# A change to a kernel

A Trainium2 kernel in raw Bass. Each change is traced through the code before it is run; then its result is given, and at the end why.

## The inputs

From the reference program:

~~~python
kernel_name = 'mk_lm_tower_d1_tok_ids768_r4_e2d473'
~~~

The reference program's inputs, by name, type and shape:

~~~text
x: int32 [16, 256]
L0_tok_emb: float32 [8000, 192]
L0_tok_Wq: float32 [192, 768]
L0_tok_bq: float32 [768]
L0_tok_Wk: float32 [192, 768]
L0_tok_bk: float32 [768]
L0_tok_Wv: float32 [192, 768]
L0_tok_bv: float32 [768]
L0_tok_Wo: float32 [768, 192]
L0_tok_bo: float32 [192]
L0_tok_W1: float32 [192, 768]
L0_tok_b1: float32 [768]
L0_tok_W2: float32 [768, 192]
L0_tok_b2: float32 [192]
L0_tok_ln1_w: float32 [256, 192]
L0_tok_ln1_b: float32 [256, 192]
L0_tok_ln2_w: float32 [256, 192]
L0_tok_ln2_b: float32 [256, 192]
L0_attn_Wq: float32 [192, 192]
L0_attn_bq: float32 [192]
L0_attn_Wk: float32 [192, 192]
L0_attn_bk: float32 [192]
L0_attn_Wv: float32 [192, 192]
L0_attn_bv: float32 [192]
L0_attn_Wpk: float32 [192, 192]
L0_attn_bpk: float32 [192]
L0_attn_Wpv: float32 [192, 192]
L0_attn_bpv: float32 [192]
L0_ffn_ln1_g: float32 [192]
L0_ffn_ln1_b: float32 [192]
L0_ffn_qkv_w: float32 [192, 576]
L0_ffn_qkv_b: float32 [576]
L0_ffn_proj_w: float32 [192, 192]
L0_ffn_proj_b: float32 [192]
L0_ffn_ln2_g: float32 [192]
L0_ffn_ln2_b: float32 [192]
L0_ffn_gate_w: float32 [192, 8]
L0_ffn_w1: float32 [8, 192, 768]
L0_ffn_b1: float32 [8, 768]
L0_ffn_w2: float32 [8, 768, 192]
L0_ffn_b2: float32 [8, 192]
~~~

## The kernel

This version passes the check below. Parts that the changes do not touch are left out, as marked.

~~~python
import concourse.bass as bass
from concourse import mybir
from contextlib import ExitStack
P = 128
B, S, D, H = 16, 256, 192, 768
V = 8000
C = 96
CK = (C, C + 1)
NT = S // P
HC = H // P
HEADS, HD = 12, 16
NJ = 3
NE = 8
CHUNK = 32
SLOTS = (0, 1)
ROUNDS = B // len(SLOTS)
STEP = 256
REG = B * S + STEP
MAX_STEPS = 2 * B * S // STEP + NE
MASKED = -1.0e30
TAKEN = -3.0e38
TAKEN_BELOW = -1.0e38
LN_EPS = 1e-5
CONSTS = {"ident": 128, "ones": 128, "mean": 128, "before": 128, "pos": 384, "mask": 384, "seq": 384,
          "phrase": 256, "real": 2, "expert": 8, "region": 8, "row": 1, "power": 4}
PE_STEPS = ["yT", "q1", "v1", "s1", "p1T", "a1", "stat1", "y1T", "f", "stat2",
            "hT", "ph", "q2", "q3", "v2", "pv", "phr", "s2", "wT", "sum",
            "xT", "qk0", "qk1", "qk2", "v3",
            "S0", "m0", "St0", "o0", "S1", "m1", "St1", "o1", "S2", "m2", "St2", "o2",
            "proj", "x2T", "logit", "rank"]
ACT_STEPS = ["yT", "v1", "p1", "y1T", "gelu", "hT", "v2", "pv", "e2", "wT",
             "xT", "qk1", "v3", "P0", "P1", "P2", "x2T", "eg"]
POOL_STEPS = ["idx", "r1", "r2", "r3", "r4", "r5", "base"]
DVE_STEPS = ["y", "q1", "max1", "p1T", "rr", "R1", "bs1", "mv1", "sq1", "st1", "nv1", "ve1", "z1", "y1",
             "R2", "bs2", "mv2", "sq2", "st2", "nv2", "ve2", "z2", "y2",
             "bs3", "mv3", "ve3", "h", "ph", "q2", "prod", "sc", "t1", "nm", "mr1", "t2", "mr2", "sel", "w",
             "den", "rden", "real", "u", "hn", "bs4", "mv4", "ve4", "x3", "qk0", "qk2",
             "max_0", "qm_0", "sh_0", "rc_0", "on_0", "max_1", "qm_1", "sh_1", "rc_1", "on_1",
             "max_2", "qm_2", "sh_2", "rc_2", "on_2",
             "xx", "bs5", "mv5", "ve5", "x2", "lg", "top", "ix", "ixf", "oh", "cnt", "dg",
             "pos", "run", "pick", "slotf", "slot", "slots", "g1a", "g1", "g2"]
EARLY = ["y", "yT", "q1", "s1", "p1T", "a1", "stat1", "y1", "y1T", "f", "stat2", "y2", "h", "h_ph", "q2", "s2",
         "w", "sum", "x3"]
LATE = ["xT", "qk", "S0", "m0", "St0", "o0", "S1", "m1", "St1", "o1", "S2", "m2", "St2", "o2",
        "proj", "x2", "x2T", "logit", "rank"]
TURNS = [x for pair in zip(LATE, EARLY) for x in pair]
class At:
    def __init__(self, names):
        self.names, self.next = names, {s: 0 for s in SLOTS}
    def step(self, s, name):
        assert self.names[self.next[s] % len(self.names)] == name, (name, self.names[self.next[s] % len(self.names)])
        self.next[s] += 1
        return 1
    def after(self, n, name):
        return n * len(self.names) + (self.names.index(name) + 1)
def block_kernel(nc, A, out):
    f32, i32, u32 = mybir.dt.float32, mybir.dt.int32, mybir.dt.uint32
    ACT = mybir.ActivationFunctionType
    ALU = mybir.AluOpType
    AX = mybir.AxisListType
    ctx = ExitStack()
    with ctx:
        def sb(name, shape, dt=f32):
            return ctx.enter_context(nc.sbuf_tensor(name, shape, dt))
        def two(name, shape, dt=f32):
            return [sb(f"{name}_{s}", shape, dt) for s in SLOTS]
        def sem(name):
            return ctx.enter_context(nc.semaphore(name))
        const = sb("const", [P, sum(CONSTS.values())])
        K, at = {}, 0
# ... lines 71 to 85 left out
        m_qk1, m_qk2, m_qpk = (sb(f"m_{x}", [C + 1, 2, D + 1]) for x in ("qk1", "qk2", "qpk"))
# ... lines 87 to 89 left out
        w_v3 = sb("w_v3", [C + 1, 2, D])
# ... lines 91 to 96 left out
        place = sb("place", [P, B, 2 * NT])
        place_t, place_s = sb("place_t", [P, B * 2 * NT]), sb("place_s", [P, B * 2 * NT])
        slot_of = sb("slot_of", [P, B, 2 * NT], u32)
        running = sb("running", [P, NE])
        emb = two("emb", [P, NT, D])
        idx = two("idx", [P, NT], i32)
        y, z, y2, h, hn, x3, x2, g_f = (two(x, [P, NT * D]) for x in ("y", "z", "y2", "h", "hn", "x3", "x2", "g_f"))
        xT = two("xT", [C + 1, 2, S])
        phT = two("phT", [C + 1, 2, S])
        qT = two("qT", [C + 1, 2, S])
        pr = two("pr", [C + 1, 2, S])
        vv, pv = two("vv", [P, NT, D]), two("pv", [P, NT, D])
        pP, pT = two("pP", [P, NT, S]), two("pT", [P, NT, S])
        sc, sr = two("sc", [P, 384]), two("sr", [P, 384])
        qk = two("qk", [P, NJ, 2, S])
        vx = two("vx", [P, NT, HEADS, 32])
        prob = two("prob", [P, 4, NT, S])
        mb = two("mb", [P, NT, P])
        sh = two("sh", [P, S])
        on = two("on", [P, NJ, S])
        sm = two("sm", [P, 96])
        top = two("top", [P, 2 * NT, 8])
        ix = two("ix", [P, NT, 8], u32)
# ... lines 120 to 125 left out
        ps = [ctx.enter_context(nc.psum_tensor(f"ps{s}", [P, 4, 512], f32)) for s in SLOTS]
        dram_x = nc.dram_tensor("expert_rows", [NE * REG, D], f32, kind="Internal").ap()
        dram_y = nc.dram_tensor("expert_results", [MAX_STEPS * STEP, D], f32, kind="Internal").ap()
        zeros = sb("zeros", [P, D])
        pad = sb("pad", [P, 2 * NE], u32)
        table = sb("table", [P, 4 * NE])
        steps_of = sb("steps_of", [P, 2 * NE], i32)
        ex, eT, eh, ey = h[0], xT[0], prob[0], y[0]
        eh = prob[0][:].rearrange("p i t n -> p (i t) n")
        back = [prob[1][:].rearrange("p i t n -> p (i t n)")[:, s * 4 * D:(s + 1) * 4 * D].rearrange("p (k d) -> p k d", d=D)
                for s in SLOTS]
        final = z
        def small(s, at, n=1):
            return sm[s][:, at:at + n]
        loaded = sem("weights_loaded")
        consts_loaded = sem("consts_loaded")
# ... lines 142 to 145 left out
        pe_done = [sem(f"pe_done_{s}") for s in SLOTS]
        act_done = [sem(f"act_done_{s}") for s in SLOTS]
# ... lines 148 to 150 left out
        scattered = [sem(f"scattered_{s}") for s in SLOTS]
        stored = sem("stored")
        dve_passed, pool_passed, pe_passed = sem("dve_passed"), sem("pool_passed"), sem("pe_passed")
# ... lines 154 to 164 left out
        final_free = [sem(f"final_free_{s}") for s in SLOTS]
        def each_step(eng, body, first=None):
            eng.wait_ge(ranked, 1)
            with eng.Fori(0, NE // 2) as pair:
                for par in range(2):
                    e = pair * 2 + par
                    count = eng.value_load(steps_of[0:1, bass.ds(e, 1)], min_val=1, max_val=B * S // STEP)
                    before = eng.value_load(steps_of[0:1, bass.ds(e + NE, 1)], min_val=0, max_val=MAX_STEPS - 1)
                    if first is not None:
                        first(par, e, before)
                    with eng.Fori(0, count) as t:
                        body(par, e, t, before + t)
        def total_steps(eng):
            return (eng.value_load(steps_of[0:1, NE - 1:NE], min_val=1, max_val=B * S // STEP)
                    + eng.value_load(steps_of[0:1, 2 * NE - 1:2 * NE], min_val=0, max_val=MAX_STEPS - 1))
        def staggered(eng, chain, now):
            running_chain, stage = {}, {}
            def half(late, early, n_late, n_early):
                if late is not None:
                    now[late] = n_late
                if early is not None:
                    now[early] = n_early
                    running_chain[early] = chain(early)
                    stage[early] = next(running_chain[early])
                for name in TURNS:
                    s = late if name in LATE else early
                    if s is not None and stage[s] == name:
                        stage[s] = next(running_chain[s], None)
            half(None, 0, None, 0)
            with eng.Fori(0, ROUNDS - 1) as n:
                half(0, 1, n, n)
                half(1, 0, n, n + 1)
            half(0, 1, ROUNDS - 1, ROUNDS - 1)
            half(1, None, ROUNDS - 1, None)
        pe_at, act_at, dve_at, pool_at = At(PE_STEPS), At(ACT_STEPS), At(DVE_STEPS), At(POOL_STEPS)
# ... lines 200 to 225 left out
            def load_rows(par, e, t, g):
                sp.wait_ge(x_turned, g + 1)
                sp.dma_start(ex[:].rearrange("p (t d) -> p t d", d=D),
                             dram_x[bass.ds(e * REG + t * STEP, STEP), :].rearrange("(t p) d -> p t d", p=P)).then_inc(x_loaded, 16)
# ... lines 230 to 246 left out
        def products(lhsT, rhs, n_chunks, width):
            for half in range(2):
                for k in range(n_chunks):
                    last = nc.tensor.matmul(ps[0][0:C + 1, half, 0:width],
                                            lhsT[:, k, half * C:half * C + C + 1], rhs[:, k, 0:width],
                                            start=(k == 0), stop=(k == n_chunks - 1))
            return last
# ... lines 254 to 256 left out
        def _(pe):
# ... lines 258 to 267 left out
            def transposes(s, src, bank):
                v = src[s][:].rearrange("p (t d) -> p t d", d=D)
                for c in range(2):
                    for t in range(NT):
                        last = nc.tensor.transpose(ps[s][0:C, bank, c * S + t * P:c * S + (t + 1) * P],
                                                   v[:, t, c * C:(c + 1) * C], ident)
                return last
            def project_T(s, w, act, bank):
                for m in range(2):
                    for c in range(2):
                        last = nc.tensor.matmul(ps[s][0:C + 1, bank, m * S:(m + 1) * S],
                                                w[0:CK[c], c, m * C:m * C + C + 1], act[s][0:CK[c], c, :],
                                                start=(c == 0), stop=(c == 1))
                return last
            def project(s, w, act, bank, rows=CK, width=D):
                for t in range(NT):
                    for c in range(2):
                        last = nc.tensor.matmul(ps[s][:, bank, t * width:(t + 1) * width],
                                                act[s][0:rows[c], c, t * P:(t + 1) * P], w[0:rows[c], c, :],
                                                start=(c == 0), stop=(c == 1))
                return last
            now = {}
            def dve(s, name):
                pe.wait_ge(dve_done[s], dve_at.after(now[s], name))
            def act(s, name):
                pe.wait_ge(act_done[s], act_at.after(now[s], name))
            def chain(s):
# ... lines 295 to 324 left out
                nc.tensor.matmul(ps[s][:, 2, 0:2], K["mean"], small(s, 8, 2), start=True,
                                 stop=True).then_inc(pe_done[s], pe_at.step(s, "stat1"))
                yield "y1T"
                dve(s, "y1")
                transposes(s, y, 0).then_inc(pe_done[s], pe_at.step(s, "y1T"))
                yield "f"
                act(s, "y1T")
                project(s, m_ff, xT, 3).then_inc(pe_done[s], pe_at.step(s, "f"))
                yield "stat2"
                dve(s, "sq2")
                nc.tensor.matmul(ps[s][:, 2, 0:2], K["mean"], small(s, 8, 2), start=True,
                                 stop=True).then_inc(pe_done[s], pe_at.step(s, "stat2"))
                yield "h"
                dve(s, "h")
# ... lines 339 to 346 left out
                act(s, "hT")
                project_T(s, m_qk2, xT, 2).then_inc(pe_done[s], pe_at.step(s, "q2"))
                project_T(s, m_qpk, xT, 3).then_inc(pe_done[s], pe_at.step(s, "q3"))
                project(s, w_v2, xT, 0).then_inc(pe_done[s], pe_at.step(s, "v2"))
                dve(s, "ph")
                project(s, w_pv, phT, 1).then_inc(pe_done[s], pe_at.step(s, "pv"))
                yield "s2"
                dve(s, "prod")
# ... lines 355 to 375 left out
                last.then_inc(pe_done[s], pe_at.step(s, "sum"))
                yield "xT"
                dve(s, "x3")
                transposes(s, h, 0).then_inc(pe_done[s], pe_at.step(s, "xT"))
                yield "qk"
                act(s, "xT")
                for j in range(NJ):
                    for r in range(2):
                        for c in range(2):
                            last = nc.tensor.matmul(ps[s][:, 1 + j, r * S:(r + 1) * S],
                                                    w_qk[0:CK[c], c, (2 * j + r) * P:(2 * j + r + 1) * P],
                                                    xT[s][0:CK[c], c, :], start=(c == 0), stop=(c == 1))
                    last.then_inc(pe_done[s], pe_at.step(s, f"qk{j}"))
                project(s, w_v3, xT, 0).then_inc(pe_done[s], pe_at.step(s, "v3"))
                for j in range(NJ):
                    yield f"S{j}"
                    if j == 0:
                        dve(s, "qk2")
                        act(s, "v3")
                    else:
                        dve(s, f"on_{j - 1}")
                    for t in range(NT):
                        for i in range(4):
                            q = slice(32 * i, 32 * i + 32)
                            last = nc.tensor.matmul(ps[s][:, i, t * S:(t + 1) * S], qk[s][q, j, 0, t * P:(t + 1) * P],
                                                    qk[s][q, j, 1, :], start=True, stop=True)
                    last.then_inc(pe_done[s], pe_at.step(s, f"S{j}"))
                    yield f"m{j}"
                    dve(s, f"max_{j}")
                    for t in range(NT):
                        last = nc.tensor.transpose(ps[s][:, 0, t * P:(t + 1) * P], mb[s][:, t, :], ident)
                    last.then_inc(pe_done[s], pe_at.step(s, f"m{j}"))
                    yield f"St{j}"
                    dve(s, f"qm_{j}")
                    for t in range(NT):
                        for i in range(4):
                            q = slice(32 * i, 32 * i + 32)
                            last = nc.tensor.matmul(ps[s][:, i, t * S:(t + 1) * S], qk[s][q, j, 1, t * P:(t + 1) * P],
                                                    qk[s][q, j, 0, :], start=True, stop=True)
                    last.then_inc(pe_done[s], pe_at.step(s, f"St{j}"))
                    yield f"o{j}"
                    act(s, f"P{j}")
                    for t in range(NT):
                        for i in range(4):
                            last = nc.tensor.matmul(ps[s][32 * i:32 * i + 32, 0, 0:S], vx[s][:, t, 4 * j + i, :],
                                                    prob[s][:, i, t, :], start=(t == 0), stop=(t == NT - 1))
                    last.then_inc(pe_done[s], pe_at.step(s, f"o{j}"))
                yield "proj"
                dve(s, "on_2")
                for t in range(NT):
                    for j in range(NJ):
                        last = nc.tensor.matmul(ps[s][:, 1, t * D:(t + 1) * D], on[s][:, j, t * P:(t + 1) * P],
# ... lines 428 to 430 left out
                dve(s, "x2")
                transposes(s, x2, 0).then_inc(pe_done[s], pe_at.step(s, "x2T"))
                yield "logit"
                act(s, "x2T")
                project(s, w_gate, xT, 2, rows=(C, C), width=NE).then_inc(pe_done[s], pe_at.step(s, "logit"))
                yield "rank"
                dve(s, "cnt")
                r = ps[s][:, 3, 0:3 * NE]
                nc.tensor.matmul(r[:, 0:NE], K["before"], cnt[s][:, 0, :], start=True, stop=True)
                nc.tensor.matmul(r[:, NE:2 * NE], K["before"], cnt[s][:, 1, :], start=True, stop=False)
                nc.tensor.matmul(r[:, NE:2 * NE], K["ones"], cnt[s][:, 0, :], start=False, stop=True)
                nc.tensor.matmul(r[:, 2 * NE:3 * NE], K["ones"], cnt[s][:, 0, :], start=True, stop=False)
                nc.tensor.matmul(r[:, 2 * NE:3 * NE], K["ones"], cnt[s][:, 1, :], start=False,
                                 stop=True).then_inc(pe_done[s], pe_at.step(s, "rank"))
            staggered(pe, chain, now)
            pe.sem_inc(x_turned, 1)
            rows = ex[:].rearrange("p (t d) -> p t d", d=D)
            def turn():
                for c in range(2):
                    for t in range(NT):
                        last = nc.tensor.transpose(ps[1][0:C, 2, c * S + t * P:c * S + (t + 1) * P],
                                                   rows[:, t, c * C:(c + 1) * C], ident)
                last.then_inc(x_turned, 1)
            pe.wait_ge(x_loaded, 16)
            turn()
            def weights(par, e, g):
                pe.wait_ge(e_loaded, e * 64 + 64)
                pe.sem_inc(pe_passed, 1)
            def step(par, e, t, g):
                def up(k):
                    w = e_w1[par][0:C, :].rearrange("p (c n) -> p c n", c=2)
                    for c in range(2):
                        last = nc.tensor.matmul(ps[0][:, k % 4, 0:STEP], w[:, c, k * P:(k + 1) * P], eT[0:C, c, :],
                                                start=(c == 0), stop=(c == 1))
                    last.then_inc(h_psum, 1)
                def down(k):
                    pe.wait_ge(h_ready, g * HC + (k + 1))
                    w = e_w2[par].rearrange("p (c n) -> p c n", c=HC)
                    for t_ in range(NT):
                        last = nc.tensor.matmul(ps[1][:, t_, 0:D], eh[:, k, t_ * P:(t_ + 1) * P], w[:, k, :],
                                                start=(k == 0), stop=(k == HC - 1))
                    return last
                pe.wait_ge(xT_ready, g + 1)
                up(0)
                for k in range(1, HC):
                    up(k)
                    if k == 1:
                        pe.wait_ge(y_ready, g + 1)
                    down(k - 1)
                pe.wait_ge(x_loaded, g * 16 + 32)
                turn()
                down(HC - 1).then_inc(y_psum, 1)
            each_step(pe, step, weights)
        @block.scalar
        def _(act):
            act.wait_ge(loaded, n_loaded)
            now = {}
            def pe(s, name):
                act.wait_ge(pe_done[s], pe_at.after(now[s], name))
            def dve(s, name):
                act.wait_ge(dve_done[s], dve_at.after(now[s], name))
            def copy_T(s, name):
                pe(s, name)
                nc.scalar.copy(xT[s][0:C, :, :], ps[s][0:C, 0, :]).then_inc(act_done[s], act_at.step(s, name))
            def affine_T(s, name, which):
                pe(s, name)
                for c in range(2):
                    last = nc.scalar.activation(xT[s][0:C, c, :], ps[s][0:C, 0, c * S:(c + 1) * S], ACT.Identity,
                                                bias=affine[:, c, which + 1:which + 2], scale=affine[:, c, which:which + 1])
                last.then_inc(act_done[s], act_at.step(s, name))
            def chain(s):
                yield "yT"
                copy_T(s, "yT")
                yield "q1"
                pe(s, "v1")
                nc.scalar.copy(vv[s][:], ps[s][:, 2, 0:NT * D]).then_inc(act_done[s], act_at.step(s, "v1"))
                yield "s1"
                dve(s, "max1")
                for t in range(NT):
                    last = nc.scalar.activation(pP[s][:, t, :], ps[s][:, 3, t * S:(t + 1) * S], ACT.Exp,
                                                bias=small(s, t), accum_out=small(s, 2 + t))
                last.then_inc(act_done[s], act_at.step(s, "p1"))
                yield "y1T"
                copy_T(s, "y1T")
                yield "f"
                pe(s, "f")
                nc.scalar.activation(g_f[s][:], ps[s][:, 3, 0:NT * D], ACT.Gelu).then_inc(
                    act_done[s], act_at.step(s, "gelu"))
                yield "h"
                copy_T(s, "hT")
                yield "q2"
                pe(s, "v2")
                nc.scalar.copy(vv[s][:], ps[s][:, 0, 0:NT * D]).then_inc(act_done[s], act_at.step(s, "v2"))
                pe(s, "pv")
                nc.scalar.copy(pv[s][:], ps[s][:, 1, 0:NT * D]).then_inc(act_done[s], act_at.step(s, "pv"))
                yield "s2"
                dve(s, "nm")
# ... lines 528 to 532 left out
                yield "w"
                pe(s, "wT")
                nc.scalar.copy(sr[s][:], ps[s][:, 3, 0:3 * P]).then_inc(act_done[s], act_at.step(s, "wT"))
                yield "xT"
                affine_T(s, "xT", 0)
                yield "qk"
                pe(s, "qk1")
                nc.scalar.copy(qk[s][:, 1, :, :], ps[s][:, 2, :]).then_inc(act_done[s], act_at.step(s, "qk1"))
                pe(s, "v3")
                nc.scalar.copy(vx[s][:, :, :, 0:HD],
                               ps[s][:, 0, 0:NT * D].rearrange("p (t h d) -> p t h d", t=NT, h=HEADS)).then_inc(
                    act_done[s], act_at.step(s, "v3"))
                for j in range(NJ):
                    yield f"St{j}"
                    pe(s, f"St{j}")
                    nc.scalar.activation(prob[s][:].rearrange("p i t n -> p (i t n)"),
                                         ps[s][:].rearrange("p i n -> p (i n)"), ACT.Exp, scale=HD ** -0.5).then_inc(
                        act_done[s], act_at.step(s, f"P{j}"))
                yield "x2T"
                affine_T(s, "x2T", 2)
                yield "logit"
                dve(s, "dg")
# ... lines 555 to 557 left out
            def weights(par, e, g):
                act.wait_ge(e_loaded, e * 64 + 64)
            def step(par, e, t, g):
                for k in range(HC):
                    act.wait_ge(h_psum, g * HC + (k + 1))
                    nc.scalar.activation(eh[:, k, :], ps[0][:, k % 4, 0:STEP], ACT.Gelu,
                                         bias=e_b1[par][:, k:k + 1]).then_inc(h_ready, 1)
            each_step(act, step, weights)
        @block.gpsimd
        def _(pool):
# ... lines 568 to 571 left out
            last.then_inc(pool_preset, 1)
            pool.wait_ge(consts_loaded, 32)
            def gather(s):
                for t in range(NT):
                    nc.gpsimd.indirect_dma_start(
                        out=emb[s][:, t, :], out_offset=None, in_=A["emb"],
                        in_offset=bass.IndirectOffsetOnAxis(ap=idx[s][:, t:t + 1].bitcast(u32), axis=0)).then_inc(gathered[s], 16)
            def load_expert(e, par):
                for dst, name in ((e_w1[par][0:C, :], "e_w1"), (e_w2[par], "e_w2"), (e_b1[par], "e_b1"), (e_b2[par], "e_b2")):
                    nc.gpsimd.dma_start(dst, A[name][bass.ds(e, 1), :, :].rearrange("e p n -> p (e n)")).then_inc(e_loaded, 16)
            pool.wait_ge(fold_cp, len(folds))
            for s in SLOTS:
                nc.gpsimd.tensor_copy(idx[s][:], ids[:, s * NT:(s + 1) * NT]).then_inc(pool_preset, 1)
                pool.wait_ge(pool_preset, 2 + s)
                gather(s)
            load_expert(0, 0)
            now = {}
            def dve(s, name):
                pool.wait_ge(dve_done[s], dve_at.after(now[s], name))
            def rsqrt(s, name, wait, at, width):
                dve(s, wait)
                nc.gpsimd.tensor_tensor(small(s, at + width, width), small(s, at, width), K["power"][:, 0:width],
                                        ALU.pow).then_inc(pool_done[s], pool_at.step(s, name))
            def chain(s):
                yield "y"
                dve(s, "y")
                nc.gpsimd.tensor_copy(idx[s][:], ids[:, bass.ds((now[s] + 1) * (2 * NT) + s * NT, NT)]).then_inc(
                    pool_done[s], pool_at.step(s, "idx"))
                pool.wait_ge(pool_done[s], pool_at.after(now[s], "idx"))
                pool.sem_inc(pool_passed, 1)
                gather(s)
                yield "stat1"
                rsqrt(s, "r1", "ve1", 14, 1)
                yield "stat2"
                rsqrt(s, "r2", "ve2", 14, 1)
                yield "y2"
                pool.wait_ge(scattered[s], now[s] * 64)
                rsqrt(s, "r3", "ve3", 20, 2)
                yield "sum"
                rsqrt(s, "r4", "ve4", 24, 4)
                yield "proj"
                rsqrt(s, "r5", "ve5", 20, 2)
                nc.gpsimd.tensor_tensor(base[:, bass.ds(now[s] * 2 + s, 1), :].rearrange("p b d -> p (b d)"), hn[s][:], x3[s][:],
# ... lines 615 to 617 left out
                pool.sem_inc(pool_passed, 1)
                for k in range(2):
                    for t in range(NT):
                        nc.gpsimd.indirect_dma_start(
                            out=dram_x, out_offset=bass.IndirectOffsetOnAxis(ap=slots[s][:, k * NT + t:k * NT + t + 1], axis=0),
                            in_=x2[s][:, t * D:(t + 1) * D], in_offset=None).then_inc(scattered[s], 16)
            staggered(pool, chain, now)
            pool.wait_ge(y_zeroed, 16)
            pool.wait_ge(padded_at, 1)
            for k in range(2 * NE):
                nc.gpsimd.indirect_dma_start(out=dram_x, out_offset=bass.IndirectOffsetOnAxis(ap=pad[:, k:k + 1], axis=0),
                                             in_=zeros[:], in_offset=None).then_inc(padded, 16)
            pool.sem_inc(y_free, 1)
            def next_weights(par, e, g):
                pool.wait_ge(y_psum, g + 1)
                pool.sem_inc(pool_passed, 1)
                load_expert((e + 1) % NE, 1 - par)
            def store(par, e, t, g):
                pool.wait_ge(y_ready, g + 2)
                pool.sem_inc(pool_passed, 1)
                row = nc.s_assert_within(g, 0, MAX_STEPS - 1, skip_runtime_bounds_check_because=(
                    "the experts' steps sum to MAX_STEPS at most: two rows for each token and a part of a step for each expert"))
                nc.gpsimd.dma_start(dram_y[bass.ds(row * STEP, STEP), :].rearrange("(t p) d -> p t d", p=P),
                                    ey[:].rearrange("p (t d) -> p t d", d=D)).then_inc(y_stored, 16)
                pool.wait_ge(y_stored, g * 16 + 16)
                pool.sem_inc(y_free, 1)
            each_step(pool, store, next_weights)
            pool.wait_ge(placed, 1)
            with pool.Fori(0, ROUNDS) as n:
                for s in SLOTS:
                    pool.wait_ge(back_free[s], n + 1)
                    nc.gpsimd.tensor_copy(slots[s][:], slot_of[:, bass.ds(n * 2 + s, 1), :].rearrange("p b k -> p (b k)")).then_inc(
                        back_idx, 1)
                    pool.wait_ge(back_idx, n * 2 + s + 1)
                    pool.sem_inc(pool_passed, 1)
                    for k in range(2 * NT):
# ... lines 654 to 657 left out
        def _(dve):
# ... lines 659 to 662 left out
            dve.wait_ge(consts_loaded, 32)
            nc.vector.tensor_copy(running[:], K["region"]).then_inc(dve_preset, 1)
            for k, (_, _, _, width, dst, bias) in enumerate(folds):
                dve.wait_ge(fold_mm, k + 1)
# ... lines 667 to 672 left out
            dve.wait_ge(dve_preset, 3)
            dve.wait_ge(pool_preset, 1 + len(SLOTS))
            dve.wait_ge(loaded, n_loaded)
            now = {}
            def pe(s, name):
                dve.wait_ge(pe_done[s], pe_at.after(now[s], name))
            def act(s, name):
                dve.wait_ge(act_done[s], act_at.after(now[s], name))
            def pool(s, name):
                dve.wait_ge(pool_done[s], pool_at.after(now[s], name))
            def mark(ins, s, name):
                ins.then_inc(dve_done[s], dve_at.step(s, name))
            def link(ins, s, name):
                mark(ins, s, name)
                dve.wait_ge(dve_done[s], dve_at.after(now[s], name))
            def plain():
                dve.sem_inc(dve_passed, 1)
            def tile(x, s, t):
                return x[s][:, t * D:(t + 1) * D]
            def sums2d(s, k):
                link(nc.vector.bn_stats(small(s, 32, 6), z[s][:]), s, f"bs{k}")
                mv = small(s, 8, 2)
                plain()
                link(nc.vector.bn_aggr(mv, small(s, 32, 6)), s, f"mv{k}")
                mark(nc.vector.scalar_tensor_tensor(mv[:, 1:2], mv[:, 0:1], mv[:, 0:1], mv[:, 1:2], ALU.mult, ALU.add),
                     s, f"sq{k}")
            def norm2d(s, k, w):
                pe(s, f"stat{k}")
                link(nc.vector.tensor_copy(small(s, 10, 2), ps[s][:, 2, 0:2]), s, f"st{k}")
                link(nc.vector.scalar_tensor_tensor(small(s, 12), small(s, 10), small(s, 10), small(s, 11),
                                                    ALU.mult, ALU.subtract), s, f"nv{k}")
                mark(nc.vector.tensor_scalar(small(s, 14), small(s, 12), -1.0, LN_EPS, ALU.mult, ALU.add), s, f"ve{k}")
                mark(nc.vector.scalar_tensor_tensor(z[s][:], z[s][:], small(s, 10), w[:], ALU.subtract, ALU.mult),
                     s, f"z{k}")
            def norm2d_out(s, k, b, dst):
                pool(s, f"r{k}")
                dve.wait_ge(dve_done[s], dve_at.after(now[s], f"z{k}"))
                link(nc.vector.scalar_tensor_tensor(dst[s][:], z[s][:], small(s, 15), b[:], ALU.mult, ALU.add),
                     s, f"y{k}")
            def row_stats(s, k, src):
                for t in range(NT):
                    last = nc.vector.bn_stats(small(s, 32 + 6 * t, 6), tile(src, s, t))
                link(last, s, f"bs{k}")
                plain()
                for t in range(NT):
                    last = nc.vector.bn_aggr(small(s, 16 + 2 * t, 2), small(s, 32 + 6 * t, 6))
                link(last, s, f"mv{k}")
            def variances(s):
                return sm[s][:, 16:20].rearrange("p (t x) -> p t x", x=2)[:, :, 1]
            def standardise(dst, src, s, r):
                for t in range(NT):
                    last = nc.vector.tensor_scalar(tile(dst, s, t), tile(src, s, t), small(s, 16 + 2 * t), small(s, r + t),
                                                   ALU.subtract, ALU.mult)
                return last
            def bands(x, s):
                return (x[s][:, 0:P], x[s][:, P:3 * P])
            def chain(s):
# ... lines 730 to 774 left out
                pe(s, "q3")
                dve.wait_ge(dve_done[s], dve_at.after(now[s], "ph"))
                mark(nc.vector.tensor_tensor(flat(pr[s]), ps[s][0:C + 1, 3, :], flat(phT[s]), ALU.mult), s, "prod")
                yield "s2"
# ... lines 779 to 808 left out
                link(nc.vector.tensor_tensor(small(s, 52, 2), small(s, 52, 2), small(s, 6, 2), ALU.add), s, "den")
                link(nc.vector.reciprocal(small(s, 54, 2), small(s, 52, 2)), s, "rden")
                link(nc.vector.tensor_tensor(small(s, 54, 2), small(s, 54, 2), K["real"], ALU.mult), s, "real")
# ... lines 812 to 824 left out
                     s, "ve4")
                yield "x3"
                pool(s, "r4")
                standardise(h, hn, s, 30)
                mark(standardise(x3, hn, s, 28), s, "x3")
                yield "qk"
                pe(s, "qk0")
                mark(nc.vector.tensor_copy(qk[s][:, 0, :, :].rearrange("p r n -> p (r n)"), ps[s][:, 1, :]), s, "qk0")
                pe(s, "qk2")
                mark(nc.vector.tensor_copy(qk[s][:, 2, :, :].rearrange("p r n -> p (r n)"), ps[s][:, 3, :]), s, "qk2")
                for j in range(NJ):
                    yield f"S{j}"
                    pe(s, f"S{j}")
                    mark(nc.vector.tensor_reduce(mb[s][:].rearrange("p t (i x) -> p t i x", x=32)[:, :, :, HD],
                                                 ps[s][:].rearrange("p i (t n) -> p t i n", t=NT), AX.X, ALU.max), s, f"max_{j}")
                    yield f"m{j}"
                    pe(s, f"m{j}")
                    q = qk[s][:, j, 0, :]
                    mark(nc.vector.tensor_tensor(q, ps[s][:, 0, 0:S], q, ALU.add), s, f"qm_{j}")
                    yield f"o{j}"
                    pe(s, f"o{j}")
                    plain()
                    link(nc.vector.stream_shuffle(sh[s][:], ps[s][:, 0, 0:S], [HD + i % HD for i in range(32)]), s, f"sh_{j}")
                    link(nc.vector.reciprocal(sh[s][:], sh[s][:]), s, f"rc_{j}")
# ... lines 849 to 871 left out
                    last = nc.vector.tensor_tensor(oh[s][:, k, :, :], K["expert"].unsqueeze(1).to_broadcast([P, NT, NE]),
                                                   chosen[:, k, :].unsqueeze(2).to_broadcast([P, NT, NE]), ALU.is_equal)
# ... lines 874 to 896 left out
            def link_v(ins):
                v_links[0] += 1
                ins.then_inc(v_chain, 1)
                dve.wait_ge(v_chain, v_links[0])
            for k in range(2):
                last = nc.vector.tensor_scalar(table[:, k * NE:(k + 1) * NE], running[:], K["row"], float(k * P), ALU.add, ALU.add)
            link_v(last)
            nc.vector.tensor_copy(pad[:], table[:, 0:2 * NE]).then_inc(padded_at, 1)
            link_v(nc.vector.tensor_tensor(table[:, 2 * NE:3 * NE], running[:], K["region"], ALU.subtract))
# ... lines 906 to 915 left out
            def spread(g):
                dve.wait_ge(x_turned, g + 2)
                for c in range(2):
                    last = nc.vector.tensor_scalar(eT[0:C, c, :], ps[1][0:C, 2, c * S:(c + 1) * S], affine[:, c, 2:3],
                                                   affine[:, c, 3:4], ALU.mult, ALU.add)
                last.then_inc(xT_ready, 1)
            def weights(par, e, g):
                dve.wait_ge(e_loaded, e * 64 + 64)
                dve.sem_inc(dve_passed, 1)
            def step(par, e, t, g):
                spread(g + 1)
                dve.wait_ge(y_psum, g + 1)
                dve.wait_ge(y_free, g + 1)
                nc.vector.tensor_tensor(ey[:].rearrange("p (t d) -> p t d", d=D), ps[1][:, 0:2, 0:D],
                                        e_b2[par].unsqueeze(1).to_broadcast([P, NT, D]), ALU.add).then_inc(y_ready, 1)
            spread(0)
            shift, jump = table[:, 3 * NE:4 * NE], table[:, 0:NE]
            link_v(nc.vector.scalar_tensor_tensor(shift, table[:, 2 * NE:3 * NE], float(STEP), K["region"], ALU.mult,
                                                  ALU.subtract))
# ... lines 935 to 964 left out
def flat(x):
    x = x[:] if not isinstance(x, bass.AP) else x
    return x.rearrange("p a b -> p (a b)")
def constants(np):
# ... lines 969 to 980 left out
    for t in range(1, S):
        first = (t - 1) // CHUNK * CHUNK
        own = 0 if t <= P else P
        ph[first - own:t - own, t] = 1.0 / (t - first)
    c["phrase"] = ph
    c["real"] = np.stack([np.arange(P) > 0, np.ones(P)], 1)
    c["expert"] = np.tile(np.arange(NE), (P, 1))
    c["region"] = np.tile(np.arange(NE) * REG, (P, 1))
    c["row"] = p
    c["power"] = np.full((P, 4), -0.5)
    return np.concatenate([c[name].astype(f) for name in CONSTS], 1)
def layouts(np, inp):
    g = {k: np.ascontiguousarray(v) for k, v in inp.items()}
# ... lines 994 to 1005 left out
    a["bo"], a["b2"] = g[t + "bo"][None, :], g[t + "b2"][None, :]
    a["a_wq"], a["a_wk"], a["a_wpk"] = (rows(g[n + w], g[n + b]).T.reshape(2, C, D + 1).transpose(1, 0, 2) for w, b in
                                        (("Wq", "bq"), ("Wk", "bk"), ("Wpk", "bpk")))
    a["w_v2"], a["w_pv"] = rows(g[n + "Wv"], g[n + "bv"]), rows(g[n + "Wpv"], g[n + "bpv"])
    w = rows(g[m + "qkv_w"], g[m + "qkv_b"])
    qk = np.zeros((D + 1, NJ, 2, 4, 32), f)
    qk[..., :HD] = w[:, :2 * D].reshape(D + 1, 2, NJ, 4, HD).transpose(0, 2, 1, 3, 4)
    qk[D, :, 1, :, HD] = -1.0
    a["w_qk"] = qk.reshape(D + 1, -1)
    a["w_v3"] = w[:, 2 * D:]
    proj = np.zeros((4, 32, NJ, D), f)
    proj[:, :HD] = g[m + "proj_w"].reshape(NJ, 4, HD, D).transpose(1, 2, 0, 3)
    proj[0, HD, 0] = g[m + "proj_b"]
    a["w_proj"] = proj.reshape(P, NJ, D)
# ... lines 1020 to 1028 left out
def kernel(**inputs):
    import numpy as np
    import concourse.bacc as bacc
    from concourse.bass_utils import run_bass_kernel_spmd as run
    nc = bacc.Bacc("TRN2", target_bir_lowering=False, num_devices=1)
    arrays = layouts(np, {k: np.asarray(v) for k, v in inputs.items()})
    A = {k: nc.dram_tensor(f"in_{k}", v.shape, mybir.dt.from_np(v.dtype), kind="ExternalInput").ap() for k, v in arrays.items()}
    out = nc.dram_tensor("result", (B, S, D), mybir.dt.float32, kind="ExternalOutput").ap()
    block_kernel(nc, A, out)
    r = run(nc, [{f"in_{k}": v for k, v in arrays.items()}], core_ids=[0])
    return r.results[0]["result"]
~~~

## The check

Each version is built for the chip and then run in the instruction-level simulator with its race detector on. The run must end, and the outputs must be finite and agree with the reference within bounds. A version can fail by a data race, a semaphore race, a deadlock, NaN or inf, wrong values, a read of memory that it has not written, or a refusal by the build. The simulator fills memory that was never written with NaN and refuses most reads of bytes that still belong to an earlier tile.

## Change 1, to the kernel above

~~~diff
--- before.py
+++ after.py
@@ -22,14 +22,14 @@
 TAKEN_BELOW = -1.0e38
 LN_EPS = 1e-5
 CONSTS = {"ident": 128, "ones": 128, "mean": 128, "before": 128, "pos": 384, "mask": 384, "seq": 384,
-          "phrase": 256, "real": 2, "expert": 8, "region": 8, "row": 1, "power": 4}
+          "phrase": 256, "real": 2, "head": 4, "expert": 8, "region": 8, "row": 1, "power": 4}
 PE_STEPS = ["yT", "q1", "v1", "s1", "p1T", "a1", "stat1", "y1T", "f", "stat2",
             "hT", "ph", "q2", "q3", "v2", "pv", "phr", "s2", "wT", "sum",
-            "xT", "qk0", "qk1", "qk2", "v3",
+            "xT", "v3", "qk0", "qk1", "qk2",
             "S0", "m0", "St0", "o0", "S1", "m1", "St1", "o1", "S2", "m2", "St2", "o2",
             "proj", "x2T", "logit", "rank"]
 ACT_STEPS = ["yT", "v1", "p1", "y1T", "gelu", "hT", "v2", "pv", "e2", "wT",
-             "xT", "qk1", "v3", "P0", "P1", "P2", "x2T", "eg"]
+             "xT", "v3", "qk1", "P0", "P1", "P2", "x2T", "eg"]
 POOL_STEPS = ["idx", "r1", "r2", "r3", "r4", "r5", "base"]
 DVE_STEPS = ["y", "q1", "max1", "p1T", "rr", "R1", "bs1", "mv1", "sq1", "st1", "nv1", "ve1", "z1", "y1",
              "R2", "bs2", "mv2", "sq2", "st2", "nv2", "ve2", "z2", "y2",
@@ -100,17 +100,20 @@
         running = sb("running", [P, NE])
         emb = two("emb", [P, NT, D])
         idx = two("idx", [P, NT], i32)
-        y, z, y2, h, hn, x3, x2, g_f = (two(x, [P, NT * D]) for x in ("y", "z", "y2", "h", "hn", "x3", "x2", "g_f"))
+        y, z, y2, h, hn, x3, x2 = (two(x, [P, NT * D]) for x in ("y", "z", "y2", "h", "hn", "x3", "x2"))
         xT = two("xT", [C + 1, 2, S])
         phT = two("phT", [C + 1, 2, S])
-        qT = two("qT", [C + 1, 2, S])
-        pr = two("pr", [C + 1, 2, S])
+        early = two("early", [P, 8 * S + 6 * P + NT * D])
+        keys = [early[s][:, 0:NJ * 4 * S].rearrange("p (j i n) -> p j i n", j=NJ, i=4) for s in SLOTS]
+        pP, pT = ([early[s][:, (2 * k) * S:(2 * k + 2) * S].rearrange("p (t n) -> p t n", t=NT) for s in SLOTS] for k in range(2))
+        pr, qT = ([early[s][0:C + 1, (2 * k) * S:(2 * k + 2) * S].rearrange("p (c n) -> p c n", c=2) for s in SLOTS]
+                  for k in range(2, 4))
+        sc, sr = ([early[s][:, 8 * S + k * 3 * P:8 * S + (k + 1) * 3 * P] for s in SLOTS] for k in range(2))
+        g_f = [early[s][:, 8 * S + 6 * P:] for s in SLOTS]
         vv, pv = two("vv", [P, NT, D]), two("pv", [P, NT, D])
-        pP, pT = two("pP", [P, NT, S]), two("pT", [P, NT, S])
-        sc, sr = two("sc", [P, 384]), two("sr", [P, 384])
-        qk = two("qk", [P, NJ, 2, S])
+        queries = two("queries", [P, NJ, S])
         vx = two("vx", [P, NT, HEADS, 32])
-        prob = two("prob", [P, 4, NT, S])
+        prob = two("prob", [P, NT, 4, S])
         mb = two("mb", [P, NT, P])
         sh = two("sh", [P, S])
         on = two("on", [P, NJ, S])
@@ -131,8 +134,8 @@
         table = sb("table", [P, 4 * NE])
         steps_of = sb("steps_of", [P, 2 * NE], i32)
         ex, eT, eh, ey = h[0], xT[0], prob[0], y[0]
-        eh = prob[0][:].rearrange("p i t n -> p (i t) n")
-        back = [prob[1][:].rearrange("p i t n -> p (i t n)")[:, s * 4 * D:(s + 1) * 4 * D].rearrange("p (k d) -> p k d", d=D)
+        eh = prob[0][:].rearrange("p t i n -> p (t i) n")
+        back = [prob[1][:].rearrange("p t i n -> p (t i n)")[:, s * 4 * D:(s + 1) * 4 * D].rearrange("p (k d) -> p k d", d=D)
                 for s in SLOTS]
         final = z
         def small(s, at, n=1):
@@ -379,6 +382,7 @@
                 transposes(s, h, 0).then_inc(pe_done[s], pe_at.step(s, "xT"))
                 yield "qk"
                 act(s, "xT")
+                project(s, w_v3, xT, 0).then_inc(pe_done[s], pe_at.step(s, "v3"))
                 for j in range(NJ):
                     for r in range(2):
                         for c in range(2):
@@ -386,19 +390,18 @@
                                                     w_qk[0:CK[c], c, (2 * j + r) * P:(2 * j + r + 1) * P],
                                                     xT[s][0:CK[c], c, :], start=(c == 0), stop=(c == 1))
                     last.then_inc(pe_done[s], pe_at.step(s, f"qk{j}"))
-                project(s, w_v3, xT, 0).then_inc(pe_done[s], pe_at.step(s, "v3"))
                 for j in range(NJ):
                     yield f"S{j}"
                     if j == 0:
                         dve(s, "qk2")
-                        act(s, "v3")
+                        act(s, "qk1")
                     else:
                         dve(s, f"on_{j - 1}")
                     for t in range(NT):
-                        for i in range(4):
-                            q = slice(32 * i, 32 * i + 32)
-                            last = nc.tensor.matmul(ps[s][:, i, t * S:(t + 1) * S], qk[s][q, j, 0, t * P:(t + 1) * P],
-                                                    qk[s][q, j, 1, :], start=True, stop=True)
+                        for i in (0, 2):
+                            last = nc.tensor.matmul(ps[s][:, 2 * t + i // 2, :], queries[s][:, j, t * P:(t + 1) * P],
+                                                    keys[s][:, j, i:i + 2, :].rearrange("p i n -> p (i n)"),
+                                                    start=True, stop=True)
                     last.then_inc(pe_done[s], pe_at.step(s, f"S{j}"))
                     yield f"m{j}"
                     dve(s, f"max_{j}")
@@ -409,16 +412,16 @@
                     dve(s, f"qm_{j}")
                     for t in range(NT):
                         for i in range(4):
-                            q = slice(32 * i, 32 * i + 32)
-                            last = nc.tensor.matmul(ps[s][:, i, t * S:(t + 1) * S], qk[s][q, j, 1, t * P:(t + 1) * P],
-                                                    qk[s][q, j, 0, :], start=True, stop=True)
+                            last = nc.tensor.matmul(ps[s][:, 2 * t + i // 2, i % 2 * S:(i % 2 + 1) * S],
+                                                    keys[s][:, j, i, t * P:(t + 1) * P], queries[s][:, j, :],
+                                                    start=True, stop=True)
                     last.then_inc(pe_done[s], pe_at.step(s, f"St{j}"))
                     yield f"o{j}"
                     act(s, f"P{j}")
                     for t in range(NT):
                         for i in range(4):
                             last = nc.tensor.matmul(ps[s][32 * i:32 * i + 32, 0, 0:S], vx[s][:, t, 4 * j + i, :],
-                                                    prob[s][:, i, t, :], start=(t == 0), stop=(t == NT - 1))
+                                                    prob[s][:, t, i, :], start=(t == 0), stop=(t == NT - 1))
                     last.then_inc(pe_done[s], pe_at.step(s, f"o{j}"))
                 yield "proj"
                 dve(s, "on_2")
@@ -536,16 +539,18 @@
                 yield "xT"
                 affine_T(s, "xT", 0)
                 yield "qk"
-                pe(s, "qk1")
-                nc.scalar.copy(qk[s][:, 1, :, :], ps[s][:, 2, :]).then_inc(act_done[s], act_at.step(s, "qk1"))
                 pe(s, "v3")
                 nc.scalar.copy(vx[s][:, :, :, 0:HD],
                                ps[s][:, 0, 0:NT * D].rearrange("p (t h d) -> p t h d", t=NT, h=HEADS)).then_inc(
                     act_done[s], act_at.step(s, "v3"))
+                pe(s, "qk1")
+                for i in range(4):
+                    nc.scalar.activation(keys[s][:, 1, i, :], ps[s][:, 2, 0:S], ACT.Copy, scale=K["head"][:, i:i + 1])
+                nc.scalar.copy(queries[s][:, 1, :], ps[s][:, 2, S:2 * S]).then_inc(act_done[s], act_at.step(s, "qk1"))
                 for j in range(NJ):
                     yield f"St{j}"
                     pe(s, f"St{j}")
-                    nc.scalar.activation(prob[s][:].rearrange("p i t n -> p (i t n)"),
+                    nc.scalar.activation(prob[s][:].rearrange("p t i n -> p (t i n)"),
                                          ps[s][:].rearrange("p i n -> p (i n)"), ACT.Exp, scale=HD ** -0.5).then_inc(
                         act_done[s], act_at.step(s, f"P{j}"))
                 yield "x2T"
@@ -605,7 +610,6 @@
                 yield "stat2"
                 rsqrt(s, "r2", "ve2", 14, 1)
                 yield "y2"
-                pool.wait_ge(scattered[s], now[s] * 64)
                 rsqrt(s, "r3", "ve3", 20, 2)
                 yield "sum"
                 rsqrt(s, "r4", "ve4", 24, 4)
@@ -621,6 +625,8 @@
                         nc.gpsimd.indirect_dma_start(
                             out=dram_x, out_offset=bass.IndirectOffsetOnAxis(ap=slots[s][:, k * NT + t:k * NT + t + 1], axis=0),
                             in_=x2[s][:, t * D:(t + 1) * D], in_offset=None).then_inc(scattered[s], 16)
+                pool.wait_ge(scattered[s], (now[s] + 1) * 64)
+                pool.sem_inc(pool_passed, 1)
             staggered(pool, chain, now)
             pool.wait_ge(y_zeroed, 16)
             pool.wait_ge(padded_at, 1)
@@ -828,18 +834,19 @@
                 standardise(h, hn, s, 30)
                 mark(standardise(x3, hn, s, 28), s, "x3")
                 yield "qk"
-                pe(s, "qk0")
-                mark(nc.vector.tensor_copy(qk[s][:, 0, :, :].rearrange("p r n -> p (r n)"), ps[s][:, 1, :]), s, "qk0")
-                pe(s, "qk2")
-                mark(nc.vector.tensor_copy(qk[s][:, 2, :, :].rearrange("p r n -> p (r n)"), ps[s][:, 3, :]), s, "qk2")
+                for j in (0, 2):
+                    pe(s, f"qk{j}")
+                    nc.vector.tensor_tensor(keys[s][:, j, :, :], ps[s][:, 1 + j, 0:S].unsqueeze(1).to_broadcast([P, 4, S]),
+                                            K["head"].unsqueeze(2).to_broadcast([P, 4, S]), ALU.mult)
+                    mark(nc.vector.tensor_copy(queries[s][:, j, :], ps[s][:, 1 + j, S:2 * S]), s, f"qk{j}")
                 for j in range(NJ):
                     yield f"S{j}"
                     pe(s, f"S{j}")
                     mark(nc.vector.tensor_reduce(mb[s][:].rearrange("p t (i x) -> p t i x", x=32)[:, :, :, HD],
-                                                 ps[s][:].rearrange("p i (t n) -> p t i n", t=NT), AX.X, ALU.max), s, f"max_{j}")
+                                                 ps[s][:].rearrange("p (t h) (i n) -> p t (h i) n", t=NT, n=S), AX.X, ALU.max), s, f"max_{j}")
                     yield f"m{j}"
                     pe(s, f"m{j}")
-                    q = qk[s][:, j, 0, :]
+                    q = queries[s][:, j, :]
                     mark(nc.vector.tensor_tensor(q, ps[s][:, 0, 0:S], q, ALU.add), s, f"qm_{j}")
                     yield f"o{j}"
                     pe(s, f"o{j}")
@@ -984,6 +991,7 @@
         ph[first - own:t - own, t] = 1.0 / (t - first)
     c["phrase"] = ph
     c["real"] = np.stack([np.arange(P) > 0, np.ones(P)], 1)
+    c["head"] = np.arange(P)[:, None] // 32 == np.arange(4)[None, :]
     c["expert"] = np.tile(np.arange(NE), (P, 1))
     c["region"] = np.tile(np.arange(NE) * REG, (P, 1))
     c["row"] = p
@@ -1009,8 +1017,8 @@
     a["w_v2"], a["w_pv"] = rows(g[n + "Wv"], g[n + "bv"]), rows(g[n + "Wpv"], g[n + "bpv"])
     w = rows(g[m + "qkv_w"], g[m + "qkv_b"])
     qk = np.zeros((D + 1, NJ, 2, 4, 32), f)
-    qk[..., :HD] = w[:, :2 * D].reshape(D + 1, 2, NJ, 4, HD).transpose(0, 2, 1, 3, 4)
-    qk[D, :, 1, :, HD] = -1.0
+    qk[..., :HD] = w[:, :2 * D].reshape(D + 1, 2, NJ, 4, HD).transpose(0, 2, 1, 3, 4)[:, :, ::-1]
+    qk[D, :, 0, :, HD] = -1.0
     a["w_qk"] = qk.reshape(D + 1, -1)
     a["w_v3"] = w[:, 2 * D:]
     proj = np.zeros((4, 32, NJ, D), f)
~~~

### Trace

1. Hunks in order.
 - `CONSTS` gains `"head": 4`; `PE_STEPS` and `ACT_STEPS` move `v3` ahead of the `qk` steps.
 - `g_f, qT, pr, pP, pT, sc, sr` become views of one `early` buffer per slot, and `keys` overlaps them. `qk` goes, `queries` comes, and `prob` becomes `[P, NT, 4, S]`.
 - `eh` and `back` follow the new `prob` axes.
 - PE: `project(s, w_v3, ...)` goes first, and S0 waits on `qk1` instead of `v3`. S, St and o use new banks and indices.
 - ACT: `v3` first, then four masked copies and a queries copy. Exp writes the new `prob`.
 - Pool: the `scattered` wait moves from `y2` to after the scatters.
 - DVE: masked key writes, query copies, a new max view, and `q` from `queries`.
 - Host: `c["head"]`, and `w_qk` with the key half first.

2. Space. Per slot the removed buffers are 1536 (g_f) + 4×2048 + 2×1536 + 6144 (qk) = 18944 bytes per partition. The added ones are 3200×4 = 12800 and 3072, together 15872. The total falls, apart from 16 bytes of constants.

3. Layout of `early`: pP 0–511, pT 512–1023, pr 1024–1535, qT 1536–2047, sc 2048–2431, sr 2432–2815, g_f 2816–3199. `keys` has 3×4×256 = 3072 columns: j=0 covers pP and pT, j=1 covers pr and qT, j=2 covers sc, sr and half of g_f. The early views do not overlap each other.

4. Does a `keys` write overtake an early read? DVE writes j=0 after `pe(s, "qk0")` and ACT writes j=1 after `pe(s, "qk1")`. PE reaches both only after `act(s, "xT")` and `dve(s, "x3")`. The first covers every earlier ACT step, `e2` and `wT` included; the second covers every earlier DVE step, `prod` and the g_f use included. PE's own reads in `s1`, `a1`, `s2` and `sum` precede qk0, and the Trainium skill says that matmuls start and complete in program order. The printed Pool steps touch none of these views. All early accesses of the slot are therefore ordered.

5. Does the next round's early phase overwrite `keys` too soon? Slot 0 runs `half(0, 1, n, n)` and then early n+1 in `half(1, 0, n, n + 1)`. The last `keys` read is St2 on PE. ACT's `gelu` waits `pe(s, "f")` of the new round. The printed `prod` waits `pe(s, "q3")`. ACT's `p1` waits `max1`, whose wait is left out, as are the `q1` and `p1T` writes; `DVE_STEPS` puts them among results that come from PE. The printed waits on PE all name steps later than St2. For the write over a write, PE itself waited for `qk2` and `qk1` at S0, so those PE results carry that order as well.

6. Do the view types still fit their uses? `flat(pr[s])` takes an AP: `x[:] if not isinstance(x, bass.AP)`. Forms such as `sr[s][:]` and `pP[s][:, t, :]` index an AP without trouble. The printed early writers `p1`, `gelu`, `prod` and `wT` fill their views whole; the preset lines and the `pT` write are left out.

7. Counters. PE now increments xT, v3, qk0, qk1, qk2, as in `PE_STEPS`; ACT increments xT, v3, qk1, as in `ACT_STEPS`; DVE keeps qk0, qk2. Every assertion in `step` holds, and 41 PE steps and 18 ACT steps remain per round. No cycle appears: ACT waits v3 then qk1, and PE issues them in that order without an ACT wait in between.

8. PSUM banks. `v3` overwrites bank 0 after `act(s, "xT")`, which ends ACT's read of it. qk0–qk2 fill banks 1, 2, 3. DVE reads banks 1 and 3, ACT banks 0 and 2, each after the finished PE step. S0 writes all four after `dve(s, "qk2")` and `act(s, "qk1")`. Does dropping the `v3` wait expose bank 0? ACT increments v3 before qk1 on the same semaphore and its queue is strict FIFO, so the qk1 count includes v3. The unmarked masked activations precede the marked queries copy on the same FIFO engine, as the unmarked DVE multiplies precede their marked copies.

9. Operands. DVE's multiply reads one PSUM tensor and one SBUF tensor, with zero-step broadcasts, and writes fp32 to SBUF. ACT's `Copy` takes scale `K["head"][:, i:i+1]`, a `[128,1]` fp32 pointer; the Trainium skill allows pointer scale for ACTIVATE, though it names separate operand handling for Copy without detail. The default bias is left alone. ACT prints only a wait on `loaded`, but reaches this read through PE and DVE, and DVE waited `consts_loaded` 32. The S matmul moves 128×512 fp32 into exactly one bank, which is the limit.

10. Values. `w_qk` has r=0 keys and r=1 queries through `[:, :, ::-1]` on the axis of size 2, and -1 sits in `qk[D, :, 0, :, HD]`, the key side. PE puts r=0 at columns 0:256 and r=1 at 256:512; `keys` reads `0:S` and `queries` reads `S:2 * S`. Rows 17–31 of each band come from zero weights, so all 128 rows are written. `head[p, i]` is 1 where p//32 == i, so a 128-row contraction with `keys[:, j, i]` leaves only head i.

11. S trip t=0, i=0: bank 0 holds heads 0 and 1; i=2: bank 1 holds heads 2 and 3. At t=1 banks 2 and 3 do the same. The max view `p (t h) (i n) -> p t (h i) n` has t step 1024, head step 256 and n step 1, so `(h i)` is the head number. `mb` gets `[P, 2, 4]` at x=HD. Its transpose adds the maximum to query row 32i+16, which was 0, and that row meets -1 in the keys of head i only. St then gives k·q minus the maximum of that query.

12. St trip t=1, i=3: bank 3, columns 256:512, flat offset 1792. In `prob` `[t, i, n]` it is 1024 + 768 = 1792. The o step reads `prob[s][:, t, i, :]`, which agrees. Two starting matmuls in one bank clear bits only, and neither accumulates, so both results stand. `eh` has 8 rows of 256 and uses 6; `back` needs 2×768 of 2048 columns.

13. Query hazards. `qm_j` overwrites `queries` after `m{j}` on PE, later than the S reads; St waits `qm_j`. S1 needs `queries[:, 1]` from ACT, covered by the `qk1` wait at S0. A new round's copies wait on PE qk steps that follow the old St2.

14. Scatter wait. Four scatters of 16 give 64 a round, and `(now[s] + 1) * 64` is met at n=0 by 64, at n=3 by 256 and at n=7 by 512. Could Pool block itself? The scatters are already issued and wait on nothing later. The old wait stood before r3 of the next round; the new one stands earlier in Pool's order, so r3 still tells DVE that `x2` and `slots` are free. `pool_passed` is incremented in the same form as beside the gathers.

15. Weighing. No printed line shows a fault. The riskiest new access is the `keys` write over the early views; `act(s, "xT")` with `dve(s, "x3")` in front of PE's qk steps closes it. The residue is the left-out presets and `max1`, `q1` and `p1T` lines, and pointer scale with `Copy`. The forecast is a pass.

Verdict before the run: it passes the check (chance of passing: 84 in 100).

### Result

The version passed the check.

## Why change 1 passed

A near version failed with a data race:

~~~text
PsumBankConflict: PSUM bank conflict (core 0): Activation READ(ps0) and the earlier DVE READ(ps0) both use PSUM bank 1, partitions 0-31, and nothing orders them: the earlier instruction is DVE instruction #82 and engine Activation is only synchronized with DVE instructions through #80.
Prior Instruction I-2605 : DVE TensorTensor wait:S[pe_done_0]>=R[DVE_tmp_2602] out=[dt.float32@early_0_set:[[3200, 128], [1, 1024]]] in=[dt.float32@ps0_set+512:[[2048, 128], [0, 4], [1, 256]], dt.float32@const_set+1922:[[1947, 128], [1, 4], [0, 256]]] op=AluOpType.mult  update:S[dve_done_0]++1
[cut]
~~~

From that version to this one:

~~~diff
--- before.py
+++ after.py
@@ -30,10 +30,10 @@
             "proj", "x2T", "logit", "rank"]
 ACT_STEPS = ["yT", "v1", "p1", "y1T", "gelu", "hT", "v2", "pv", "e2", "wT",
-             "xT", "v3", "km1", "q", "P0", "P1", "P2", "x2T", "eg"]
+             "xT", "v3", "qk1", "P0", "P1", "P2", "x2T", "eg"]
 POOL_STEPS = ["idx", "r1", "r2", "r3", "r4", "r5", "base"]
 DVE_STEPS = ["y", "q1", "max1", "p1T", "rr", "R1", "bs1", "mv1", "sq1", "st1", "nv1", "ve1", "z1", "y1",
              "R2", "bs2", "mv2", "sq2", "st2", "nv2", "ve2", "z2", "y2",
              "bs3", "mv3", "ve3", "h", "ph", "q2", "prod", "sc", "t1", "nm", "mr1", "t2", "mr2", "sel", "w",
-             "den", "rden", "real", "u", "hn", "bs4", "mv4", "ve4", "x3", "km0", "km2",
+             "den", "rden", "real", "u", "hn", "bs4", "mv4", "ve4", "x3", "qk0", "qk2",
              "max_0", "qm_0", "sh_0", "rc_0", "on_0", "max_1", "qm_1", "sh_1", "rc_1", "on_1",
              "max_2", "qm_2", "sh_2", "rc_2", "on_2",
@@ -394,6 +394,6 @@
                     yield f"S{j}"
                     if j == 0:
-                        dve(s, "km2")
-                        act(s, "q")
+                        dve(s, "qk2")
+                        act(s, "qk1")
                     else:
                         dve(s, f"on_{j - 1}")
@@ -546,8 +546,6 @@
                 pe(s, "qk1")
                 for i in range(4):
-                    last = nc.scalar.activation(keys[s][:, 1, i, :], ps[s][:, 2, 0:S], ACT.Copy, scale=K["head"][:, i:i + 1])
-                last.then_inc(act_done[s], act_at.step(s, "km1"))
-                pe(s, "qk2")
-                nc.scalar.copy(queries[s][:], ps[s][:, 1:4, S:2 * S]).then_inc(act_done[s], act_at.step(s, "q"))
+                    nc.scalar.activation(keys[s][:, 1, i, :], ps[s][:, 2, 0:S], ACT.Copy, scale=K["head"][:, i:i + 1])
+                nc.scalar.copy(queries[s][:, 1, :], ps[s][:, 2, S:2 * S]).then_inc(act_done[s], act_at.step(s, "qk1"))
                 for j in range(NJ):
                     yield f"St{j}"
@@ -839,6 +837,7 @@
                 for j in (0, 2):
                     pe(s, f"qk{j}")
-                    mark(nc.vector.tensor_tensor(keys[s][:, j, :, :], ps[s][:, 1 + j, 0:S].unsqueeze(1).to_broadcast([P, 4, S]),
-                                                 K["head"].unsqueeze(2).to_broadcast([P, 4, S]), ALU.mult), s, f"km{j}")
+                    nc.vector.tensor_tensor(keys[s][:, j, :, :], ps[s][:, 1 + j, 0:S].unsqueeze(1).to_broadcast([P, 4, S]),
+                                            K["head"].unsqueeze(2).to_broadcast([P, 4, S]), ALU.mult)
+                    mark(nc.vector.tensor_copy(queries[s][:, j, :], ps[s][:, 1 + j, S:2 * S]), s, f"qk{j}")
                 for j in range(NJ):
                     yield f"S{j}"
~~~

The easiest place to break was the evacuation of the three qk banks, because DVE and ACT share that work. In the near version ACT alone copied all queries with `ps[s][:, 1:4, S:2 * S]`, a read of banks 1, 2 and 3. DVE at the same time read banks 1 and 3 for the masked keys (`km0`, `km2`). ACT had waited only on PE's `qk2`, not on those DVE steps.

The message names the pair: an Activation read of `ps0` and a DVE TensorTensor read at `ps0_set+512`, bank 1, with nothing ordering them. The rule is that two engines may not access one PSUM bank and quadrant at once, reads against reads included, even in disjoint columns. It comes from the message, and the Trainium skill's PSUM page states it too.

In the passing version each bank has one reader. DVE takes keys and queries of banks 1 and 3 through `mark(nc.vector.tensor_copy(queries[s][:, j, :], ps[s][:, 1 + j, S:2 * S]), s, f"qk{j}")`. ACT takes bank 0 (`v3`) and bank 2 through `nc.scalar.copy(queries[s][:, 1, :], ps[s][:, 2, S:2 * S])`. S0 then waits for `qk2` and `qk1` before PE writes the four banks again.

The trace in hindsight. The forecast was right. Step 8 decided it: "DVE reads banks 1 and 3, ACT banks 0 and 2", exactly the split that the near version lacked. Step 15 ranked the `keys` overlap as riskiest; the near run shows the bank split to be the tighter spot. One detail of step 3 is false: `keys` ends at column 3071 and g_f spans 2816–3199, so j=2 covers 256 of its 384 columns, two thirds and not half; nothing later rests on that fraction. Steps 4, 5 and 6 rested in part on left-out lines (`e2`, `max1`, `q1`, `p1T`, presets); the pass settles those doubts for the simulator, and the doubt about pointer scale with `Copy` for the build and simulator. None of this was run on a chip here.

To carry over. When two engines evacuate PSUM results of one stage, list the banks that each instruction reads, every bank of a multi-bank slice included, and check that any bank touched by both has a wait between them, even for two reads of disjoint columns.
